# A change to a kernel

A Trainium2 kernel in raw Bass. Each change is traced through the code before it is run; then its result is given, and at the end why.

## The inputs

From the reference program:

~~~python
kernel_name = 'mk_cond_resid_d2_seqx_r2_f672d7'
_drawn_inputs = setup_inputs
def setup_inputs(seed: int=0):
    np.random.seed(seed)
    _w = jnp.asarray
    def _rec_inputs():
        import jax
        import jax.numpy as jnp
        _rk = jax.random.key(seed)
        x = -0.000125 + 0.9999 * jax.random.normal(jax.random.fold_in(_rk, 1), (16, 512, 512), jnp.float32)
        _lenS = 512 - jax.random.randint(jax.random.fold_in(_rk, 7), (16,), 0, max(1, 512 // 4) + 1, jnp.int32)
        _lenS2 = 512 - jax.random.randint(jax.random.fold_in(_rk, 8), (16,), 0, max(1, 512 // 4) + 1, jnp.int32)
        cond_1024 = -0.00493535 + 1.00056 * jax.random.normal(jax.random.fold_in(_rk, 11), (16, 512), jnp.float32)
        return (x, cond_1024)
    x, cond_1024 = _rec_inputs()
    def _L0_cond_setup():
        import jax, jax.numpy as jnp
        import numpy as np
        import math
        N, T, D, H = (64, 256, 512, 512)
        key = jax.random.key(seed)
        k1, k2, k3, k4 = jax.random.split(key, 4)
        x = jax.random.normal(k1, (N, T, D), dtype=jnp.float32)
        h0 = jax.random.normal(k2, (N, H), dtype=jnp.float32)
        Wx = jax.random.normal(k3, (D, 4 * H), dtype=jnp.float32) / math.sqrt(D)
        Wh = jax.random.normal(k4, (H, 4 * H), dtype=jnp.float32) / math.sqrt(H)
        b = jnp.zeros((4 * H,), dtype=jnp.float32)
        return {'x': x, 'h0': h0, 'Wx': Wx, 'Wh': Wh, 'b': b}
    _L0_cond_all = _L0_cond_setup()
    _L0_cond_in = {k: v for k, v in _L0_cond_all.items() if k in ('Wx', 'Wh', 'b')}
    del _L0_cond_all
    def _L1_cond_setup():
        import jax, jax.numpy as jnp
        import numpy as np
        N, T, D, H = (128, 256, 512, 512)
        key = jax.random.key(seed)
        k1, k2, k3, k4 = jax.random.split(key, 4)
        x = jax.random.normal(k1, (N, T, D), dtype=jnp.float32)
        h0 = jax.random.normal(k2, (N, H), dtype=jnp.float32)
        Wx = jax.random.normal(k3, (D, H), dtype=jnp.float32) / np.sqrt(D)
        Wh = jax.random.normal(k4, (H, H), dtype=jnp.float32) / np.sqrt(H)
        b = jnp.zeros((H,), dtype=jnp.float32)
        return {'x': x, 'h0': h0, 'Wx': Wx, 'Wh': Wh, 'b': b}
    _L1_cond_all = _L1_cond_setup()
    _L1_cond_in = {k: v for k, v in _L1_cond_all.items() if k in ('Wx', 'Wh', 'b')}
    del _L1_cond_all
    return {'x': x, 'cond_1024': cond_1024, 'L0_cond_Wx': _L0_cond_in['Wx'], 'L0_cond_Wh': _L0_cond_in['Wh'], 'L0_cond_b': _L0_cond_in['b'], 'L1_cond_Wx': _L1_cond_in['Wx'], 'L1_cond_Wh': _L1_cond_in['Wh'], 'L1_cond_b': _L1_cond_in['b']}
def setup_inputs(seed=0):
    import zlib
    import numpy as np
    out = dict(_drawn_inputs(seed))
    spreads = {'L0_cond_b': (0.0, 0.1), 'L1_cond_b': (0.0, 0.1)}
    factors = {}
    for name, (base, spread) in spreads.items():
        noise = np.random.default_rng([zlib.crc32(name.encode()), seed]).standard_normal(out[name].shape)
        drawn = base * np.exp(spread * noise) if base else spread * noise
        out[name] = jnp.asarray(drawn.astype(out[name].dtype))
    for name, factor in factors.items():
        out[name] = (out[name] * factor).astype(out[name].dtype)
    return out
~~~

## The kernel

This version passes the check below.

~~~python
from contextlib import ExitStack
import numpy as np
import concourse.bass as bass
from concourse import mybir
BATCH, STEPS, DIM = 16, 512, 512
P = 128
SUB = DIM // P
QUADS, QUAD = 4, 32
GATES = 4
HALVES = 2
SUBH = SUB // HALVES
BLOCKS = GATES * SUB
BLOCKSH = BLOCKS // HALVES
COLS, COLSH = BLOCKS * QUAD, BLOCKSH * QUAD
COLS1 = SUB * QUAD
CHUNK = 16
CHUNKS = STEPS // CHUNK
GROUP = 8
GROUPS = STEPS // GROUP
PAIR = 2
PAIRS = STEPS // PAIR
SPAN = 2 * PAIR
SPANS, PER_CHUNK = STEPS // SPAN, CHUNK // SPAN
UNITS_OF_PART = (0, 4, 7, 11, 14)
SLOTS = SPAN * SPANS - 5
Y0_PAIRS = 4
LAG = 4
H_SCALE = 2.0 ** 15
CELL = SUB * BATCH
CELLH = CELL // HALVES
fp32, fp16, i32 = mybir.dt.float32, mybir.dt.float16, mybir.dt.int32
ALU = mybir.AluOpType
ACT = mybir.ActivationFunctionType
def residual_lstm_rnn(nc, xT, h0T, wx0, wh0, b0, wx1, wh1, b1, yT):
    with ExitStack() as ctx:
        def sb(name, shape, dt=fp32):
            return ctx.enter_context(nc.sbuf_tensor(name, shape, dt))
        def pb(name):
            return ctx.enter_context(nc.psum_tensor(name, [P, 512], fp32))
        def sem(name):
            return ctx.enter_context(nc.semaphore(name))
        wx0_sb = sb("wx0_sb", [P, SUB, QUADS, COLS])
        wh0_sb = sb("wh0_sb", [P, SUB, QUADS, COLS])
        wx1_sb = sb("wx1_sb", [P, SUB, QUADS, COLS1])
        wh1_sb = sb("wh1_sb", [P, SUB, QUADS, COLS1])
        wh0_part = [sb(f"wh0_part{i}", [P, SUB, QUADS, COLS], fp16) for i in range(2)]
        wh1_parts = sb("wh1_parts", [P, SUB, QUADS, SUB, 2, QUAD], fp16)
        wx0_sums = sb("wx0_sums", [P, 4, SUBH, QUADS, COLSH])
        b0_sb, b1_sb = sb("b0_sb", [P, COLS]), sb("b1_sb", [P, COLS1])
        b0_diff = sb("b0_diff", [P, COLSH])
        zeros = sb("zeros", [P, 512], fp16)
        largest_slice, largest_slice1 = sb("largest_slice", [P, SUB]), sb("largest_slice1", [P, SUB])
        largest = [sb(f"largest{l}", [P, 1]) for l in range(2)]
        largest_all = [sb(f"largest_all{l}", [P, 1]) for l in range(2)]
        power = [sb(f"power{l}", [P, 1]) for l in range(2)]
        w_scale = [sb(f"w_scale{l}", [P, 1]) for l in range(2)]
        unscale = [sb(f"unscale{l}", [P, 1]) for l in range(2)]
        partition = sb("partition", [P, 1], i32)
        odd = sb("odd", [P, 1], i32)
        mask, mask_half = sb("mask", [P, PAIR]), sb("mask_half", [P, PAIR])
        mask_scaled = [sb(f"mask_scaled{l}", [P, PAIR]) for l in range(2)]
        h_first = sb("h_first", [P, SUB, 2 * BATCH])
        h0_parts = sb("h0_parts", [P, SUB, 2 * BATCH], fp16)
        h1_parts = sb("h1_parts", [P, SUB, 2 * BATCH], fp16)
        x_sb = sb("x_sb", [P, 2, SUB, CHUNK, BATCH])
        x_sums = sb("x_sums", [P, 2, 4, SUBH, PER_CHUNK, PAIR * BATCH])
        v_sb = sb("v_sb", [P, COLSH])
        c22_sb = [sb(f"c22_sb{i}", [P, COLSH]) for i in range(2)]
        y0 = sb("y0", [P, Y0_PAIRS, SUB, PAIR, BATCH])
        y1 = sb("y1", [P, 2, SUB, GROUP, BATCH])
        turned0 = sb("turned0", [P, HALVES, BLOCKSH, 2 * BATCH])
        gates_cell = sb("gates_cell", [P, HALVES, GATES + 1, CELLH])
        uv = sb("uv", [P, HALVES, 2, CELLH])
        o_scaled = sb("o_scaled", [P, HALVES, CELLH])
        h0_full = sb("h0_full", [P, CELL])
        pre0_sb, tanh_c_sb = sb("pre0_sb", [P, BLOCKSH * BATCH]), sb("tanh_c_sb", [P, CELLH])
        rec1_low, rec1_sum = sb("rec1_low", [P, SUB, QUAD]), sb("rec1_sum", [P, SUB, QUAD])
        turned1 = sb("turned1", [P, SUB, 2 * BATCH])
        pre1 = sb("pre1", [P, CELL])
        h1_full = sb("h1_full", [P, CELL])
        rec0_first_ps, rec0_second_ps = [pb(f"rec0_first_ps{parity}") for parity in range(2)], pb("rec0_second_ps")
        in0_ps, c1_ps = [pb(f"in0_ps{i}") for i in range(2)], pb("c1_ps")
        rnn_ps, gate_ps = pb("rnn_ps"), pb("gate_ps")
        rec1_ps = rnn_ps[:, 0:2 * COLS1]
        rec1_by_part = rec1_ps.rearrange("p (b w c) -> p b w c", w=2, c=QUAD)
        in1_ps = [rnn_ps[:, (i + 2) * COLS1:(i + 3) * COLS1] for i in range(2)]
        pre0 = [gate_ps[:, 0:BLOCKSH * BATCH], pre0_sb[:, :]]
        z_ps, v_ps = ([in0_ps[i][:, lo:lo + COLSH] for i in range(2)] for lo in (0, COLSH))
        c11_ps, c12_ps = c1_ps[:, 0:COLSH], c1_ps[:, COLSH:COLS]
        tanh_c = [gate_ps[:, BLOCKSH * BATCH:BLOCKSH * BATCH + CELLH], tanh_c_sb[:, :]]
        wx0_in = [sem(f"wx0_in{k}") for k in range(SUB)]
        wh0_in = [sem(f"wh0_in{k}") for k in range(SUB)]
        wh1_in, wx1_in, b0_in, b1_in, h_in = (sem(n) for n in ("wh1_in", "wx1_in", "b0_in", "b1_in", "h_in"))
        x_in = [sem(f"x_in{i}") for i in range(2)]
        y1_out = [sem(f"y1_out{i}") for i in range(2)]
        zeroed, h_zeroed, cell_zeroed, numbered = sem("zeroed"), sem("h_zeroed"), sem("cell_zeroed"), sem("numbered")
        banks_begun, b0_doubled, wh0_doubled, wx0_doubled = (
            sem("banks_begun"), sem("b0_doubled"), sem("wh0_doubled"), sem("wx0_doubled"))
        prep, largest_done, reduced, masked, scaled = (
            sem("prep"), sem("largest_done"), sem("reduced"), sem("masked"), sem("scaled"))
        w_high, w_low = sem("w_high"), sem("w_low")
        def sem_by_half(name):
            return [sem(f"{name}_{half}") for half in range(HALVES)]
        wx0_summed, x_summed, b0_diff_done = sem("wx0_summed"), sem("x_summed"), sem("b0_diff_done")
        first_biased, first_done = sem("first_biased"), sem("first_done")
        slot_done, z_biased, v_biased, c11_begun = sem("slot_done"), sem("z_biased"), sem("v_biased"), sem("c11_begun")
        v_copied, c12_begun, c22_done = sem("v_copied"), sem("c12_begun"), sem("c22_done")
        seed0_done = sem_by_half("seed0_done")
        rec0_done, turned0_done, pre0_done = (sem_by_half(n) for n in ("rec0_done", "turned0_done", "pre0_done"))
        gates_done, uv_done, cell_done = (sem_by_half(n) for n in ("gates_done", "uv_done", "cell_done"))
        o_scaled_done, tanh_c_done = sem_by_half("o_scaled_done"), sem_by_half("tanh_c_done")
        h0_full_done, h0_ready = sem_by_half("h0_full_done"), sem_by_half("h0_ready")
        y0_done = sem("y0_done")
        in1_biased, in1_done, seed1_done = sem("in1_biased"), sem("in1_done"), sem("seed1_done")
        rec1_done, turned1_done, pre1_done = sem("rec1_done"), sem("turned1_done"), sem("pre1_done")
        rec1_copied, rec1_summed = sem("rec1_copied"), sem("rec1_summed")
        h1_full_done, h1_high, h1_ready, y1_done = (
            sem("h1_full_done"), sem("h1_high"), sem("h1_ready"), sem("y1_done"))
        def rec0_ps(t, half):
            return (rec0_second_ps if half else rec0_first_ps[t % 2])[:, 0:COLSH]
        def slots_until(t):
            return min(t, SLOTS - 1) + 2
        def loads(v):
            return 16 * (v // 2 + 1)
        def g_columns(tile):
            return tile.rearrange("p q (h c) -> p (q h) c", h=HALVES)[:, :, COLSH - SUBH * QUAD:COLSH]
        END = STEPS + LAG + 1
        block = ctx.enter_context(nc.Block())
        @block.sync
        def _(sp):
            sp.dma_start(b0_sb[:, :], b0).then_inc(b0_in, 16)
            for k in range(SUB):
                sp.dma_start(wh0_sb[:, k], wh0[:, k]).then_inc(wh0_in[k], 16)
            sp.dma_start(x_sb[:, 0], xT[0]).then_inc(x_in[0], 16)
            sp.dma_start(b1_sb[:, :], b1).then_inc(b1_in, 16)
            sp.wait_ge(h_zeroed, 1)
            sp.dma_start(h_first[:, :, 0:BATCH], h0T).then_inc(h_in, 16)
            for k in range(SUB):
                sp.dma_start(wx0_sb[:, k], wx0[:, k]).then_inc(wx0_in[k], 16)
            sp.dma_start(wh1_sb[:, :], wh1).then_inc(wh1_in, 16)
            sp.dma_start(wx1_sb[:, :], wx1).then_inc(wx1_in, 16)
            sp.dma_start(x_sb[:, 1], xT[1]).then_inc(x_in[1], 16)
            for t in range(LAG + 1, END):
                v = t // CHUNK
                if t % CHUNK == 0 and v + 1 < CHUNKS:
                    sp.wait_ge(y0_done, t)
                    sp.wait_ge(slot_done, slots_until(t - 6))
                    sp.dma_start(x_sb[:, (v + 1) % 2], xT[v + 1]).then_inc(x_in[(v + 1) % 2], 16)
                s = t - LAG - 1
                if s % GROUP == GROUP - 1:
                    slot = s // GROUP % 2
                    sp.wait_ge(y1_done, s + 1)
                    sp.dma_start(yT[s // GROUP], y1[:, slot]).then_inc(y1_out[slot], 16)
            for slot in range(2):
                sp.wait_ge(y1_out[slot], 16 * GROUPS // 2)
        @block.gpsimd
        def _(pool):
            nc.gpsimd.memset(zeros[:, :], 0.0).then_inc(zeroed, 1)
            nc.gpsimd.memset(h_first[:, :, :], 0.0).then_inc(h_zeroed, 1)
            nc.gpsimd.memset(gates_cell[:, :, GATES], 0.0).then_inc(cell_zeroed, 1)
            nc.gpsimd.iota(partition[:, :], [[0, 1]], 0, 1).then_inc(numbered, 1)
            def reduce_largest(l):
                pool.wait_ge(largest_done, l + 1)
                nc.gpsimd.partition_all_reduce(largest_all[l][:, :], largest[l][:, :], P,
                                               bass.bass_isa.ReduceOp.max).then_inc(reduced, 1)
            def sum_x(v, i):
                x = x_sb[:, v % 2].rearrange("p k (g r t) n -> p r k g (t n)", g=PER_CHUNK, r=2)
                a11, a12, a21, a22 = x[:, 0, 0:SUBH], x[:, 0, SUBH:SUB], x[:, 1, 0:SUBH], x[:, 1, SUBH:SUB]
                sums = x_sums[:, v % 2]
                if i == 0:
                    pool.wait_ge(x_in[v % 2], loads(v))
                    if v >= 2:
                        pool.wait_ge(slot_done, slots_until((v - 1) * CHUNK - 6))
                if i in (1, 3):
                    pool.wait_ge(x_summed, 4 * v + i)
                out, one, op, other = ((sums[:, 0], a21, ALU.add, a22), (sums[:, 1], sums[:, 0], ALU.subtract, a11),
                                       (sums[:, 2], a11, ALU.subtract, a21), (sums[:, 3], a12, ALU.subtract, sums[:, 1]))[i]
                nc.gpsimd.tensor_tensor(out, one, other, op).then_inc(x_summed, 1)
            def sum_wx0(i):
                b11, b12 = wx0_sb[:, 0:SUBH, :, 0:COLSH], wx0_sb[:, 0:SUBH, :, COLSH:COLS]
                b21, b22 = wx0_sb[:, SUBH:SUB, :, 0:COLSH], wx0_sb[:, SUBH:SUB, :, COLSH:COLS]
                if i < 2:
                    pool.wait_ge(wx0_doubled, SUBH * (i + 1))
                if i in (1, 3):
                    pool.wait_ge(wx0_summed, i)
                one, other = ((b12, b11), (b22, wx0_sums[:, 0]), (b22, b12), (b21, wx0_sums[:, 1]))[i]
                nc.gpsimd.tensor_tensor(wx0_sums[:, i], one, other, ALU.subtract).then_inc(wx0_summed, 1)
            pool.wait_ge(b0_doubled, 1)
            nc.gpsimd.tensor_tensor(b0_diff[:, :], b0_sb[:, COLSH:COLS], b0_sb[:, 0:COLSH], ALU.subtract).then_inc(b0_diff_done, 1)
            for i in range(4):
                sum_x(0, i)
            reduce_largest(0)
            for i in range(4):
                sum_wx0(i)
            reduce_largest(1)
            for t in range(STEPS):
                v, c = divmod(t, CHUNK)
                if 3 <= c < 7 and v + 1 < CHUNKS:
                    pool.wait_ge(rec0_done[0], t + 1)
                    sum_x(v + 1, c - 3)
        @block.tensor
        def _(pe):
            def tiles(out, states, weights):
                for q in range(QUADS):
                    last = nc.tensor.matmul(out[QUAD * q:QUAD * (q + 1)], states, weights(q), start=False, stop=True,
                                            tile_position=(0, QUAD * q), skip_group_check=True)
                return last
            def begin_banks():
                pe.wait_ge(zeroed, 1)
                for bank in (*in0_ps, c1_ps, rnn_ps, *rec0_first_ps, rec0_second_ps):
                    for q in range(QUADS):
                        last = nc.tensor.matmul(bank[QUAD * q:QUAD * (q + 1), :], zeros[:, 0:2 * BATCH], zeros[:, :],
                                                start=True, stop=True, tile_position=(0, QUAD * q))
                last.then_inc(banks_begun, 1)
            def x_pair(g, second, k):
                v, c = divmod(SPAN * g, CHUNK)
                c += PAIR if second else 0
                return x_sb[:, v % 2, k, c:c + PAIR].rearrange("p t n -> p (t n)")
            def x_sum(g, i, k):
                return x_sums[:, g // PER_CHUNK % 2, i, k, g % PER_CHUNK]
            def wx0_block(k_half, half):
                return lambda k, q: wx0_sb[:, k_half * SUBH + k, q, half * COLSH:(half + 1) * COLSH]
            def wx0_sum(i):
                return lambda k, q: wx0_sums[:, i, k, q]
            def sums_ready(g, i):
                pe.wait_ge(x_summed, 4 * (g // PER_CHUNK) + i + 1)
                if g == 1:
                    pe.wait_ge(wx0_summed, i + 1)
            def first_span():
                pe.wait_ge(x_in[0], 16)
                pe.wait_ge(first_biased, 1)
                for k_half in range(HALVES):
                    for n, (out, second, half) in enumerate(((c11_ps, 0, 0), (c12_ps, 0, 1), (z_ps[0], 1, 0), (v_ps[0], 1, 1))):
                        for k in range(SUBH):
                            if n == 0:
                                pe.wait_ge(wx0_doubled, k_half * SUBH + k + 1)
                            last = tiles(out, x_pair(0, second, k_half * SUBH + k),
                                         lambda q: wx0_block(k_half, half)(k, q))
                last.then_inc(first_done, 1)
            def units(g, first, end):
                z = z_ps[g % 2]
                products = (
                    (z, lambda k: x_pair(g, 0, k), wx0_block(0, 0)),
                    (v_ps[g % 2], lambda k: x_sum(g, 0, k), wx0_sum(0)),
                    (z, lambda k: x_sum(g, 1, k), wx0_sum(1)),
                    (c11_ps, lambda k: x_pair(g, 0, SUBH + k), wx0_block(1, 0)),
                    (z, lambda k: x_sum(g, 2, k), wx0_sum(2)),
                    (c12_ps, lambda k: x_sum(g, 3, k), wx0_block(1, 1)),
                    (z, lambda k: x_pair(g, 1, SUBH + k), wx0_sum(3)),
                )
                sum_of = {1: 0, 2: 1, 4: 2, 5: 3}
                for u in range(first, end):
                    j, k = divmod(u, 2)
                    if k == 0:
                        if j == 0 and g % PER_CHUNK == 0:
                            pe.wait_ge(x_in[g // PER_CHUNK % 2], loads(g // PER_CHUNK))
                        if j in sum_of:
                            sums_ready(g, sum_of[j])
                    out, states, weights = products[j]
                    last = tiles(out, states(k), lambda q: weights(k, q))
                last.then_inc(slot_done, 1)
            def first_recurrent0():
                for half in range(HALVES):
                    pe.wait_ge(seed0_done[half], 1)
                    for k in range(SUB):
                        last = tiles(rec0_ps(0, half), h_first[:, k],
                                     lambda q: wh0_sb[:, k, q, half * COLSH:(half + 1) * COLSH])
                    last.then_inc(rec0_done[half], 1)
            def recurrent0(t):
                def group(half, k, part):
                    cols = slice(half * COLSH, (half + 1) * COLSH)
                    return tiles(rec0_ps(t, half), h0_parts[:, k], lambda q: wh0_part[part][:, k, q, cols])
                pe.wait_ge(seed0_done[0], t + 1)
                pe.wait_ge(h0_ready[0], t)
                for k in range(SUBH):
                    for part in range(2):
                        group(0, k, part)
                pe.wait_ge(seed0_done[1], t + 1)
                group(1, 0, 0)
                pe.wait_ge(h0_ready[1], t)
                for k in range(SUBH, SUB):
                    for part in range(2):
                        last = group(0, k, part)
                last.then_inc(rec0_done[0], 1)
                for k in range(SUB):
                    for part in range(0 if k else 1, 2):
                        last = group(1, k, part)
                last.then_inc(rec0_done[1], 1)
            def input1(r, half):
                pe.wait_ge(in1_biased, r + 1)
                pe.wait_ge(y0_done, PAIR * (r + 1))
                for k in (range(SUB - 1, SUB) if half else range(SUB - 1)):
                    last = tiles(in1_ps[r % 2], y0[:, r % Y0_PAIRS, k].rearrange("p t n -> p (t n)"), lambda q: wx1_sb[:, k, q])
                if half == HALVES - 1:
                    last.then_inc(in1_done, 1)
            def recurrent1(s):
                if s:
                    pe.wait_ge(h1_ready, s)
                for k in range(SUB):
                    if s:
                        last = tiles(rec1_ps, h1_parts[:, k], lambda q: wh1_parts[:, k, q].rearrange("p b w c -> p (b w c)"))
                    else:
                        last = tiles(rec1_by_part[:, :, 0], h_first[:, k], lambda q: wh1_sb[:, k, q])
                last.then_inc(rec1_done, 1)
            begin_banks()
            first_span()
            units(1, 0, 2)
            for t in range(STEPS + LAG):
                if t == 0:
                    pe.wait_ge(h_in, 16)
                    pe.wait_ge(wh0_doubled, SUB)
                    first_recurrent0()
                    pe.wait_ge(seed0_done[0], 2)
                    pe.wait_ge(c11_begun, 1)
                    units(1, 2, UNITS_OF_PART[2])
                elif t < STEPS:
                    if t == 1:
                        pe.wait_ge(w_low, 1)
                    recurrent0(t)
                    if t < SLOTS:
                        g, part = divmod(t + 5, SPAN)
                        pe.wait_ge(seed0_done[0], t + 2)
                        if part == 0:
                            pe.wait_ge(z_biased, g - 1)
                        elif part == 1:
                            pe.wait_ge(c11_begun, g)
                        elif part == 2:
                            pe.wait_ge(c12_begun, g)
                        else:
                            pe.wait_ge(c22_done, g)
                            if g + 1 < SPANS:
                                pe.wait_ge(v_biased, g)
                        units(g, UNITS_OF_PART[part], UNITS_OF_PART[part + 1])
                s = t - LAG
                if s >= 0:
                    pe.wait_ge(seed1_done, s + 1)
                    if s % 2 and s // 2 + 2 < PAIRS:
                        pe.wait_ge(in1_biased, s // 2 + 3)
                if 2 <= t < STEPS:
                    if t == 2:
                        pe.wait_ge(wx1_in, 16)
                    r, half = divmod(t - 2, PAIR)
                    input1(r, half)
                elif t == STEPS:
                    for half in range(HALVES):
                        input1(PAIRS - 1, half)
                if s == 0:
                    pe.wait_ge(wh1_in, 16)
                    recurrent1(0)
                elif s > 0:
                    if s == 1:
                        pe.wait_ge(w_low, 2)
                    recurrent1(s)
        @block.vector
        def _(dve):
            def abs_max(out, in_):
                return nc.vector.tensor_reduce(out, in_, mybir.AxisListType.X, ALU.max, apply_absolute_value=True)
            def flat(tile):
                return tile.rearrange("p q c -> p (q c)")
            for k in range(SUB):
                dve.wait_ge(wh0_doubled, k + 1)
                last = abs_max(largest_slice[:, k:k + 1], flat(wh0_sb[:, k]))
            last.then_inc(prep, 1)
            dve.wait_ge(prep, 1)
            abs_max(largest[0][:, :], largest_slice[:, :]).then_inc(largest_done, 1)
            dve.wait_ge(numbered, 1)
            nc.vector.tensor_scalar(odd[:, :], partition[:, :], 4, 1, ALU.logical_shift_right,
                                    ALU.bitwise_and).then_inc(prep, 1)
            dve.wait_ge(prep, 2)
            nc.vector.tensor_copy(mask[:, 1:2], odd[:, :]).then_inc(prep, 1)
            dve.wait_ge(prep, 3)
            nc.vector.tensor_scalar(mask[:, 0:1], mask[:, 1:2], -1.0, 1.0, ALU.mult, ALU.add).then_inc(masked, 1)
            def find_scale(l, done):
                dve.wait_ge(reduced, l + 1)
                nc.vector.tensor_scalar(largest_all[l][:, :], largest_all[l][:, :], 2.0 ** -90, None,
                                        ALU.max).then_inc(prep, 1)
                dve.wait_ge(prep, done + 1)
                nc.vector.tensor_scalar(power[l][:, :].bitcast(i32), largest_all[l][:, :].bitcast(i32), 0x7F800000, None,
                                        ALU.bitwise_and).then_inc(prep, 1)
                dve.wait_ge(prep, done + 2)
                nc.vector.tensor_scalar(w_scale[l][:, :].bitcast(i32), power[l][:, :].bitcast(i32), -1.0,
                                        float((2 * 127 + 14) << 23), ALU.mult, ALU.add).then_inc(prep, 1)
                dve.wait_ge(prep, done + 3)
                dve.wait_ge(masked, 1)
                nc.vector.tensor_scalar(mask_scaled[l][:, :], mask[:, :], w_scale[l][:, :], H_SCALE / (l + 1), ALU.mult, ALU.mult)
                if l == 1:
                    nc.vector.tensor_scalar(mask_half[:, :], mask[:, :], 0.5, None, ALU.mult)
                nc.vector.tensor_scalar(unscale[l][:, :], power[l][:, :], (0.5 if l == 0 else 1.0) * 2.0 ** -14 / H_SCALE, None,
                                        ALU.mult).then_inc(scaled, 1)
                dve.wait_ge(scaled, l + 1)
                return done + 3
            def low_part(w32, l, high, low, high_done):
                dve.wait_ge(w_high, high_done)
                return nc.vector.scalar_tensor_tensor(low, w32, w_scale[l][:, :], high, ALU.mult, ALU.subtract)
            done = find_scale(0, 3)
            for k in range(SUB):
                for q in range(QUADS):
                    last = low_part(wh0_sb[:, k, q], 0, wh0_part[0][:, k, q], wh0_part[1][:, k, q], k * QUADS + q + 1)
            last.then_inc(w_low, 1)
            def rnn_largest():
                dve.wait_ge(wh1_in, 16)
                for k in range(SUB):
                    last = abs_max(largest_slice1[:, k:k + 1], flat(wh1_sb[:, k]))
                last.then_inc(prep, 1)
                dve.wait_ge(prep, done + 1)
                abs_max(largest[1][:, :], largest_slice1[:, :]).then_inc(largest_done, 1)
            def rnn_low_parts():
                for k in range(SUB):
                    w32 = wh1_sb[:, k].rearrange("p q (b c) -> p (q b) c", c=QUAD)
                    high, low = (wh1_parts[:, k, :, :, w].rearrange("p q b c -> p (q b) c") for w in range(2))
                    last = low_part(w32, 1, high, low, SUB * QUADS + k + 1)
                last.then_inc(w_low, 1)
            def slices(ap):
                return ap.rearrange("p (s n) -> p s n", n=BATCH)
            def turn0(half, t):
                dve.wait_ge(rec0_done[half], t + 1)
                nc.vector.transpose(turned0[:, half].rearrange("p b n -> p (b n)"),
                                    rec0_ps(t, half)).then_inc(turned0_done[half], 1)
            def add0(half, n):
                dve.wait_ge(turned0_done[half], n)
                nc.vector.tensor_tensor(slices(pre0[half]), turned0[:, half, :, 0:BATCH], turned0[:, half, :, BATCH:],
                                        ALU.add).then_inc(pre0_done[half], 1)
            def begin_c12(g, t):
                dve.wait_ge(slot_done, slots_until(t - 1))
                dve.wait_ge(v_copied, g)
                dve.wait_ge(seed0_done[1], t + 1)
                nc.vector.tensor_tensor(c12_ps, z_ps[g % 2], v_sb[:, :], ALU.add).then_inc(c12_begun, 1)
            def finish_c22(g, t):
                dve.wait_ge(slot_done, slots_until(t - 1))
                if g >= 2:
                    dve.wait_ge(seed0_done[1], SPAN * (g - 1))
                nc.vector.tensor_tensor(c22_sb[g % 2][:, :], z_ps[g % 2], v_sb[:, :], ALU.add).then_inc(c22_done, 1)
            def gate_products(half, n):
                dve.wait_ge(gates_done[half], n)
                nc.vector.scalar_tensor_tensor(uv[:, half], gates_cell[:, half, 0:2], 1.0, gates_cell[:, half, 3:5],
                                               ALU.add, ALU.mult).then_inc(uv_done[half], 1)
            def cell(half, n):
                dve.wait_ge(uv_done[half], n)
                nc.vector.scalar_tensor_tensor(gates_cell[:, half, GATES], uv[:, half, 1], 0.5, uv[:, half, 0],
                                               ALU.mult, ALU.add).then_inc(cell_done[half], 1)
            def state_cols(half):
                return slice(half * CELLH, (half + 1) * CELLH), slice(half * SUBH, (half + 1) * SUBH)
            def state_high(half, n):
                cols, subs = state_cols(half)
                dve.wait_ge(tanh_c_done[half], n)
                nc.vector.tensor_tensor(h0_parts[:, subs, 0:BATCH], slices(o_scaled[:, half]), slices(tanh_c[half]), ALU.mult)
            def state_full(half, n):
                cols, subs = state_cols(half)
                nc.vector.tensor_tensor(h0_full[:, cols], o_scaled[:, half], tanh_c[half],
                                        ALU.mult).then_inc(h0_full_done[half], 1)
            def state_low(half, n):
                cols, subs = state_cols(half)
                dve.wait_ge(h0_full_done[half], n)
                nc.vector.tensor_tensor(h0_parts[:, subs, BATCH:], slices(h0_full[:, cols]), h0_parts[:, subs, 0:BATCH],
                                        ALU.subtract).then_inc(h0_ready[half], 1)
            def add_y0(t):
                v = t // CHUNK
                if t % CHUNK == 0:
                    dve.wait_ge(x_in[v % 2], loads(v))
                nc.vector.scalar_tensor_tensor(y0[:, t // PAIR % Y0_PAIRS, :, t % PAIR], slices(h0_full[:, :]), 1.0 / H_SCALE,
                                               x_sb[:, v % 2, :, t % CHUNK], ALU.mult, ALU.add).then_inc(y0_done, 1)
            def sum1(s):
                dve.wait_ge(rec1_copied, s + 1)
                nc.vector.tensor_tensor(rec1_sum[:, :, :], rec1_by_part[:, :, 0], rec1_low[:, :, :],
                                        ALU.add).then_inc(rec1_summed, 1)
            def turn1(s):
                dve.wait_ge(rec1_summed, s + 1)
                nc.vector.transpose(turned1[:, :].rearrange("p b n -> p (b n)"),
                                    rec1_sum[:, :].rearrange("p b c -> p (b c)")).then_inc(turned1_done, 1)
            def add1(s):
                dve.wait_ge(turned1_done, s + 1)
                nc.vector.tensor_tensor(slices(pre1[:, :]), turned1[:, :, 0:BATCH], turned1[:, :, BATCH:],
                                        ALU.add).then_inc(pre1_done, 1)
            def state1_high(s):
                dve.wait_ge(h1_full_done, s + 1)
                nc.vector.tensor_scalar(h1_parts[:, :, 0:BATCH], slices(h1_full[:, :]), H_SCALE, None,
                                        ALU.mult).then_inc(h1_high, 1)
            def state1_low(s):
                dve.wait_ge(h1_high, s + 1)
                nc.vector.scalar_tensor_tensor(h1_parts[:, :, BATCH:], slices(h1_full[:, :]), H_SCALE, h1_parts[:, :, 0:BATCH],
                                               ALU.mult, ALU.subtract).then_inc(h1_ready, 1)
            def add_y1(s):
                slot = s // GROUP % 2
                if s % GROUP == 0 and s >= 2 * GROUP:
                    dve.wait_ge(y1_out[slot], 16 * (s // GROUP // 2))
                nc.vector.tensor_tensor(y1[:, slot, :, s % GROUP], y0[:, s // PAIR % Y0_PAIRS, :, s % PAIR],
                                        slices(h1_full[:, :]), ALU.add).then_inc(y1_done, 1)
            for t in range(END):
                n, s = t + 1, t - LAG - 1
                lstm, rnn = t < STEPS, s >= 0
                g, part = divmod(t + 5, SPAN)
                if t == 0:
                    rnn_largest()
                    dve.wait_ge(cell_zeroed, 1)
                if rnn:
                    sum1(s)
                    turn1(s)
                if lstm:
                    if t < SLOTS and part == 2:
                        begin_c12(g, t)
                    elif t < SLOTS and part == 3:
                        finish_c22(g, t)
                    turn0(0, t)
                if rnn:
                    add1(s)
                if lstm:
                    add0(0, n)
                    turn0(1, t)
                    add0(1, n)
                    gate_products(0, n)
                    cell(0, n)
                if rnn:
                    state1_high(s)
                    state1_low(s)
                if lstm:
                    gate_products(1, n)
                    state_high(0, n)
                    cell(1, n)
                    state_full(0, n)
                    state_low(0, n)
                    state_high(1, n)
                    state_full(1, n)
                    state_low(1, n)
                if rnn:
                    add_y1(s)
                if lstm:
                    add_y0(t)
                if t == 2:
                    find_scale(1, done + 1)
                elif t == 3:
                    rnn_low_parts()
        @block.scalar
        def _(act):
            def double(tile):
                return nc.scalar.activation(tile, tile, ACT.Copy, scale=2.0)
            def bias_z(g):
                return nc.scalar.activation(z_ps[g % 2], b0_sb[:, 0:COLSH], ACT.Copy)
            def bias_v(g):
                return nc.scalar.activation(v_ps[g % 2], b0_diff[:, :], ACT.Copy)
            def copy_v(g):
                if g >= 2:
                    act.wait_ge(c22_done, g - 1)
                nc.scalar.activation(v_sb[:, :], v_ps[g % 2], ACT.Copy).then_inc(v_copied, 1)
            def begin_c11(g):
                return nc.scalar.activation(c11_ps, z_ps[g % 2], ACT.Copy)
            def bias1(r):
                nc.scalar.activation(in1_ps[r % 2], b1_sb[:, :], ACT.Copy).then_inc(in1_biased, 1)
            def flat(tile):
                return tile.rearrange("p q c -> p (q c)")
            def high_part(w32, l, high):
                nc.scalar.activation(high, w32, ACT.Copy, scale=w_scale[l][:, :]).then_inc(w_high, 1)
            def seed0(half, t):
                g, part = divmod(t, SPAN)
                source = ((c11_ps, c12_ps) if part < PAIR else (z_ps[g % 2], c22_sb[g % 2][:, :]))[half]
                if half == 0 and t >= 2:
                    act.wait_ge(turned0_done[0], t - 1)
                if half == 1 and t >= 1:
                    act.wait_ge(turned0_done[1], t)
                own = (mask_scaled[0] if t else mask)[:, t % PAIR:t % PAIR + 1]
                return nc.scalar.activation(rec0_ps(t, half), source, ACT.Copy, scale=own).then_inc(seed0_done[half], 1)
            def in1_by_part(i):
                return in1_ps[i].rearrange("p (b w c) -> p b w c", w=1, c=QUAD).broadcast_to([P, SUB, 2, QUAD])
            def seed1(s):
                act.wait_ge(in1_done, s // PAIR + 1)
                if s:
                    act.wait_ge(rec1_summed, s)
                own = (mask_scaled[1] if s else mask_half)[:, s % PAIR:s % PAIR + 1]
                nc.scalar.activation(rec1_by_part, in1_by_part(s // PAIR % 2), ACT.Copy, scale=own).then_inc(seed1_done, 1)
            def copy_low1(s):
                act.wait_ge(rec1_done, s + 1)
                nc.scalar.activation(rec1_low[:, :, :], rec1_by_part[:, :, 1], ACT.Copy).then_inc(rec1_copied, 1)
            def tanh1(s):
                act.wait_ge(pre1_done, s + 1)
                nc.scalar.activation(h1_full[:, :], pre1[:, :], ACT.Tanh,
                                     scale=unscale[1][:, :] if s else 1.0).then_inc(h1_full_done, 1)
            def gates(half, t):
                act.wait_ge(pre0_done[half], t + 1)
                nc.scalar.activation(gates_cell[:, half, 0:GATES].rearrange("p g n -> p (g n)"), pre0[half],
                                     ACT.Tanh, scale=unscale[0][:, :] if t else 0.5).then_inc(gates_done[half], 1)
            def o_half(half, t):
                act.wait_ge(gates_done[half], t + 1)
                nc.scalar.activation(o_scaled[:, half], gates_cell[:, half, 2], ACT.Copy, bias=H_SCALE / 2,
                                     scale=H_SCALE / 2).then_inc(o_scaled_done[half], 1)
            def tanh_cell(half, t):
                act.wait_ge(cell_done[half], t + 1)
                nc.scalar.activation(tanh_c[half], gates_cell[:, half, GATES], ACT.Tanh,
                                     scale=0.5).then_inc(tanh_c_done[half], 1)
            act.wait_ge(b0_in, 16)
            double(g_columns(b0_sb[:, :].rearrange("p (q c) -> p q c", q=1))).then_inc(b0_doubled, 1)
            for k in range(SUB):
                act.wait_ge(wh0_in[k], 16)
                double(g_columns(wh0_sb[:, k])).then_inc(wh0_doubled, 1)
            act.wait_ge(banks_begun, 1)
            act.wait_ge(b0_doubled, 1)
            for out, cols in ((c11_ps, 0), (c12_ps, COLSH), (z_ps[0], 0)):
                nc.scalar.activation(out, b0_sb[:, cols:cols + COLSH], ACT.Copy)
            nc.scalar.activation(v_ps[0], b0_sb[:, COLSH:COLS], ACT.Copy)
            bias_z(1)
            act.wait_ge(b0_diff_done, 1)
            bias_v(1).then_inc(first_biased, 1)
            act.wait_ge(b1_in, 16)
            for r in range(2):
                bias1(r)
            high_parts = [(k, q) for k in range(SUB) for q in range(QUADS)]
            for k in range(SUB):
                act.wait_ge(wx0_in[k], 16)
                double(g_columns(wx0_sb[:, k])).then_inc(wx0_doubled, 1)
                act.wait_ge(scaled, 1)
                for j, q in high_parts[2 * k:2 * k + 2]:
                    high_part(wh0_sb[:, j, q], 0, wh0_part[0][:, j, q])
            for j, q in high_parts[2 * SUB:2 * SUB + 3]:
                high_part(wh0_sb[:, j, q], 0, wh0_part[0][:, j, q])
            act.wait_ge(masked, 1)
            act.wait_ge(first_done, 1)
            seed0(0, 0)
            seed0(1, 0)
            nc.scalar.activation(c22_sb[0][:, :], v_ps[0], ACT.Copy)
            for j, q in high_parts[2 * SUB + 3:]:
                high_part(wh0_sb[:, j, q], 0, wh0_part[0][:, j, q])
            for t in range(END):
                s = t - LAG
                g, part = divmod(t + 5, SPAN)
                ahead = t < SLOTS
                if t < STEPS:
                    act.wait_ge(slot_done, slots_until(t - 1))
                    if t:
                        seed0(1, t)
                if s >= 1:
                    copy_low1(s - 1)
                if t < STEPS:
                    if ahead and part == 2:
                        copy_v(g)
                    if t + 1 < STEPS:
                        seed0(0, t + 1)
                    if part == 0 and g < SPANS:
                        act.wait_ge(seed0_done[0], t + 2)
                        bias_z(g).then_inc(z_biased, 1)
                    elif part == 1 and ahead:
                        act.wait_ge(seed0_done[0], t + 2)
                        begin_c11(g).then_inc(c11_begun, 1)
                    elif part == 3 and g + 1 < SPANS:
                        bias_v(g + 1).then_inc(v_biased, 1)
                if t == 3:
                    act.wait_ge(scaled, 2)
                    for k in range(SUB):
                        high_part(wh1_sb[:, k].rearrange("p q (b c) -> p (q b) c", c=QUAD), 1,
                                  wh1_parts[:, k, :, :, 0].rearrange("p q b c -> p (q b) c"))
                if 0 <= s < STEPS:
                    seed1(s)
                if t < STEPS:
                    gates(0, t)
                if s >= 1:
                    tanh1(s - 1)
                if t < STEPS:
                    o_half(0, t)
                    gates(1, t)
                    tanh_cell(0, t)
                if s >= 0 and s % 2 and s // 2 + 2 < PAIRS:
                    act.wait_ge(seed1_done, s + 1)
                    bias1(s // 2 + 2)
                if t < STEPS:
                    o_half(1, t)
                    tanh_cell(1, t)
def kernel(x, cond_1024, L0_cond_Wx, L0_cond_Wh, L0_cond_b, L1_cond_Wx, L1_cond_Wh, L1_cond_b):
    import concourse.bacc as bacc
    from concourse.bass_utils import run_bass_kernel_spmd
    def laid(a, shape, order):
        return np.ascontiguousarray(np.asarray(a).reshape(shape).transpose(order))
    def gates(a):
        a = np.asarray(a)
        return a.reshape(*a.shape[:-1], GATES, HALVES, SUBH * P).swapaxes(-3, -2).reshape(a.shape)
    def in_tiles(w, blocks):
        return laid(w, (SUB, P, blocks, QUADS, QUAD), (1, 0, 3, 2, 4)).reshape(P, SUB, QUADS, blocks * QUAD)
    def on_rows(b, blocks):
        return np.repeat(laid(b, (blocks, QUADS, QUAD), (1, 0, 2)).reshape(QUADS, blocks * QUAD), QUAD, axis=0)
    arrays = {
        "xT": laid(x, (BATCH, CHUNKS, CHUNK, SUB, P), (1, 4, 3, 2, 0)),
        "h0T": laid(cond_1024, (BATCH, SUB, P), (2, 1, 0)),
        "wx0": in_tiles(gates(L0_cond_Wx), BLOCKS),
        "wh0": in_tiles(gates(L0_cond_Wh), BLOCKS),
        "b0": on_rows(gates(L0_cond_b), BLOCKS),
        "wx1": in_tiles(L1_cond_Wx, SUB),
        "wh1": in_tiles(L1_cond_Wh, SUB),
        "b1": on_rows(L1_cond_b, SUB),
    }
    nc = bacc.Bacc("TRN2", target_bir_lowering=False, num_devices=1)
    args = [nc.dram_tensor(n, a.shape, mybir.dt.from_np(a.dtype), kind="ExternalInput").ap() for n, a in arrays.items()]
    out = nc.dram_tensor("yT", (GROUPS, P, SUB, GROUP, BATCH), fp32, kind="ExternalOutput").ap()
    residual_lstm_rnn(nc, *args, out)
    r = run_bass_kernel_spmd(nc, [arrays], core_ids=[0])
    y = np.asarray(r.results[0]["yT"])
    return np.ascontiguousarray(y.transpose(4, 0, 3, 2, 1)).reshape(BATCH, STEPS, DIM)
~~~

## The check

Each version is built for the chip and then run in the instruction-level simulator with its race detector on. The run must end, and the outputs must be finite and agree with the reference within bounds. A version can fail by a data race, a semaphore race, a deadlock, NaN or inf, wrong values, a read of memory that it has not written, or a refusal by the build. The simulator fills memory that was never written with NaN and refuses most reads of bytes that still belong to an earlier tile.

## Change 1, to the kernel above

~~~diff
--- before.py
+++ after.py
@@ -494,12 +494,14 @@
                     dve.wait_ge(cell_zeroed, 1)
                 if rnn:
                     sum1(s)
+                if lstm and t < SLOTS:
+                    if part == 2:
+                        begin_c12(g, t)
+                    elif part == 3:
+                        finish_c22(g, t)
+                if rnn:
                     turn1(s)
                 if lstm:
-                    if t < SLOTS and part == 2:
-                        begin_c12(g, t)
-                    elif t < SLOTS and part == 3:
-                        finish_c22(g, t)
                     turn0(0, t)
                 if rnn:
                     add1(s)
@@ -508,9 +510,11 @@
                     turn0(1, t)
                     add0(1, n)
                     gate_products(0, n)
+                if rnn:
+                    state1_high(s)
+                if lstm:
                     cell(0, n)
                 if rnn:
-                    state1_high(s)
                     state1_low(s)
                 if lstm:
                     gate_products(1, n)
@@ -520,10 +524,10 @@
                     state_low(0, n)
                     state_high(1, n)
                     state_full(1, n)
-                    state_low(1, n)
                 if rnn:
                     add_y1(s)
                 if lstm:
+                    state_low(1, n)
                     add_y0(t)
                 if t == 2:
                     find_scale(1, done + 1)
@@ -628,15 +632,17 @@
                 if s >= 1:
                     copy_low1(s - 1)
                 if t < STEPS:
-                    if ahead and part == 2:
-                        copy_v(g)
                     if t + 1 < STEPS:
                         seed0(0, t + 1)
+                    if t == 1:
+                        copy_v(1)
                     if part == 0 and g < SPANS:
                         act.wait_ge(seed0_done[0], t + 2)
                         bias_z(g).then_inc(z_biased, 1)
                     elif part == 1 and ahead:
                         act.wait_ge(seed0_done[0], t + 2)
+                        if g > 1:
+                            copy_v(g)
                         begin_c11(g).then_inc(c11_begun, 1)
                     elif part == 3 and g + 1 < SPANS:
                         bias_v(g + 1).then_inc(v_biased, 1)
~~~

### Trace

1. The hunks, in order.
- Vector loop, top: `begin_c12(g, t)` and `finish_c22(g, t)` move from after `turn1(s)` to between `sum1(s)` and `turn1(s)`. They touch `in0_ps`, `c1_ps`, `v_sb`, `c22_sb`, `c12_begun` and `c22_done`.
- Vector, middle: `state1_high(s)` moves ahead of `cell(0, n)`. It touches `h1_parts`, `h1_full` and `h1_high`.
- Vector, end: `state_low(1, n)` moves behind `add_y1(s)`. It touches `h0_parts`, `h0_full` and `h0_ready[1]`.
- Scalar loop: `copy_v(g)` moves from part 2 to part 1, just before `begin_c11(g)`. For g = 1 it stays at t = 1 but follows `seed0(0, 2)`. It touches `v_ps`, `v_sb` and `v_copied`.

2. Count `slot_done`. `units(1, 0, 2)` gives 1, the call at t = 0 gives 2, and the call at step t gives t + 2. The scalar wait `slots_until(t - 1)` is t + 1, so at step t the units of step t − 1 have finished.

3. Is v complete when `copy_v(g)` reads it one step sooner? `UNITS_OF_PART = (0, 4, 7, 11, 14)` puts units 0 to 3 in part 0. Product 1, the v product, is units 2 and 3. For g = 2, part 0 is t = 3 and part 1 is t = 4; the scalar wait at t = 4 is 5, reached by the units of t = 3. Middle trip g = 64: part 0 at t = 251, copy at t = 252, wait 253, met by t = 251. Last trip g = 127: part 0 at t = 503, copy at t = 504, wait 505. Complete in all three.

4. Why g = 1 is separate: at t = 0, `divmod(5, 4)` is (1, 1), and only units 0 and 1 have run, so v is unfinished. The `g > 1` test skips it there. `if t == 1: copy_v(1)` runs after the wait for `slot_done` 2, which covers `units(1, 2, 7)`. Each g from 1 to 127 is copied exactly once, so `v_copied` equals g after `copy_v(g)`, as `begin_c12` expects.

5. Could TensorE write bank `in0_ps[g % 2]` during the new read? The Trainium skill's PSUM page makes two engines on one bank and quadrant a collision even at different columns. Part 1 units 4 and 5 write z in that bank, but PE first runs `pe.wait_ge(c11_begun, g)`. That increment is on `begin_c11`, behind `copy_v` on the scalar queue, which the same skill's PSUM page describes as strict FIFO; `begin_c11` itself reads that same bank after it. FIFO issue alone would be thin evidence of completion, but `first_biased` carries several earlier activations in the same manner, and part 2's `c12_begun` depends explicitly on `v_copied`. For the exact part 1 pair, the ordering is the in-order scalar stream ending in `c11_begun`. For g = 1, the z writes at t = 1 wait for `c12_begun` 1, and `begin_c12` waits for `v_copied` 1, so that trip has an explicit chain.

6. Does VectorE use that bank at the same time? During part 1 of g its latest reads are of z of g − 1, the other bank. `begin_c12(g)` waits for `v_copied` g, then reads the bank. During part 2 the scalar `seed0(0, t + 1)` at t = 4m + 1 reads `z_ps[m % 2]` while g = m + 1. Different banks.

7. Is `v_sb` overwritten while still needed? `copy_v(g)` for g ≥ 2 keeps `act.wait_ge(c22_done, g - 1)`. The last reader of the old `v_sb` is `finish_c22(g - 1)`, which sits at part 3, two steps before. For g = 2 that is t = 2 against the copy at t = 4. That wait closes the write-after-read, and its target lies two vector steps back, so it adds no cycle.

8. Scalar reads of `c22_sb` carry no wait of their own in `seed0`. For group m, `seed0(1, 4m + 2)` reads it; `copy_v(m + 1)` now waits for `c22_done` m at t = 4m instead of 4m + 1, still earlier. For m = 127 there is no further copy, but PE at t = 506 waits `c22_done` 127 before its units, and the scalar engine waits for that slot (508) at later steps. Ordered.

9. `begin_c12` earlier: it keeps waits on `slot_done`, `v_copied` and `seed0_done[1]` t + 1. The last guards the old `c12_ps`, read by `seed0(1, t)` at t % 4 = 1. In bank `c1_ps`, PE unit 6 ran at t − 1 and is counted; unit 7 waits for `c12_begun`. The scalar's next seed reads z. No collision in `c1_ps` remains.

10. Could the earlier vector waits deadlock? `begin_c12` at t needs scalar `seed0(1, t)`, `copy_low1(t - 5)` and, at t = 1, `seed0(0, 2)`. The last waits for `turned0_done[0]` ≥ 1, from vector step 0. `copy_low1` needs `rec1_done` from PE step t − 1. Neither needs `turn1` of step t. Scalar `seed1` waits for `rec1_summed`, which `sum1` has already given. `finish_c22` needs only PE's step t − 1 and an old seed. The queue drains.

11. `state1_high(s)` before `cell(0, n)`: it waits for `h1_full_done`, from scalar `tanh1`. That stands after `gates(0, t)` and before `o_half` and `tanh_cell(0, t)`, so it never waits for `cell(0)`. Its input `pre1_done` comes from `add1`, earlier on VectorE; `gates(0)` needs `add0(0)`, also earlier. `h1_parts` is free, because `sum1` followed `rec1_copied`, which followed `rec1_done`. `state1_low` keeps its `h1_high` wait. For t from 512 to 516 only the rnn calls run, in valid order.

12. `state_low(1, n)` after `add_y1`: its `h0_full_done[1]` wait moves with it, and still precedes `add_y0`, which reads both halves of `h0_full`. `add_y1` reads `y0` at pair (t − 5)//2, two or three pairs behind t//2 among four slots, and `h1_full`, already waited for by `state1_high`; `add_y0`'s new write lands elsewhere. Its wait on `y1_out` concerns the group two earlier: at s = 16 it needs the first store, issued once `y1_done` is 8. Sync's x load at t = 16 waits for older steps only. So `h0_ready[1]` is delayed, not blocked. At t ≥ 512 only `add_y1` runs.

13. No value changes: operands, scales and dtypes are the same, and no new memory is used. The riskiest access is the earlier `copy_v` read of `v_ps`, closed by `slot_done` t + 1 before it and `c11_begun` after it, with `c22_done` guarding `v_sb`. No fault was found; the forecast is that the version will pass.

Verdict before the run: it passes the check (chance of passing: 91 in 100).

### Result

The version passed the check. It also gave the right result on a Trainium2 chip.

## Why change 1 passed

A near version failed with a data race:

~~~text
PsumBankConflict: PSUM bank conflict (core 0): PE WRITE(in0_ps1) and the earlier Activation READ(in0_ps1) both use PSUM bank 4, partitions 0-31, and nothing orders them: the earlier instruction is Activation instruction #39 and engine PE is only synchronized with Activation instructions through #38.
Prior Instruction I-79547 : ACT Activation out=[dt.float32@v_sb_set:[[256, 128], [1, 256]]] in=[dt.float32@in0_ps1_set+256:[[512, 128], [1, 256]], 0, 1, 0] func=ActivationFunctionType.Copy  update:S[v_copied]++1
[cut]
~~~

From that version to this one:

~~~diff
--- before.py
+++ after.py
@@ -635,4 +635,6 @@
                     if t + 1 < STEPS:
                         seed0(0, t + 1)
+                    if t == 1:
+                        copy_v(1)
                     if part == 0 and g < SPANS:
                         act.wait_ge(seed0_done[0], t + 2)
@@ -640,6 +642,7 @@
                     elif part == 1 and ahead:
                         act.wait_ge(seed0_done[0], t + 2)
+                        if g > 1:
+                            copy_v(g)
                         begin_c11(g).then_inc(c11_begun, 1)
-                        copy_v(g)
                     elif part == 3 and g + 1 < SPANS:
                         bias_v(g + 1).then_inc(v_biased, 1)
~~~

The change could most easily have broken at the earlier scalar read of `v_ps[g % 2]`, which shares a bank with `z_ps[g % 2]`. PE waits for `c11_begun` before it writes that bank again.

For g of 2 and more, `copy_v(g)` now stands before `begin_c11(g).then_inc(c11_begun, 1)`. The wait that releases PE therefore also covers the read.

For g = 1 that place would be t = 0, before units 2 and 3 have formed v. `if t == 1: copy_v(1)` puts the read behind the wait for `slot_done` 2. PE's next units wait for `c12_begun` 1, which `begin_c12` raises only after `v_copied` 1.

The near version had `copy_v(g)` behind `begin_c11(g)`. Counting the scalar engine's activations from 1, waits left out, `begin_c11(1)` at t = 0 is #38 and `copy_v(1)` is #39, exactly the message's numbers. `c11_begun` released PE through #38, and `units(1, 2, 7)` then wrote the bank. The write is likely unit 2's, into v itself, as that is PE's first write after the wait; the message as shown does not print its address.

The deciding rule is in the message: a semaphore orders the scalar queue only up to the instruction that raises it. The Trainium skill's PSUM page adds that two engines on one bank and quadrant collide, whatever the bytes.

The trace in hindsight. The forecast was right. Step 5 decided it, with steps 3 and 4 for when v is complete. 

Recounted: `slot_done` is t + 2 after PE's step t; copies for g = 2, 64 and 127 fall at t = 4, 252 and 504 against waits of 5, 253 and 505. Step 13's `c11_begun` closing line serves g of 2 and more; g = 1 rests on `v_copied` and `c12_begun`, as step 5 says.

Step 5 called FIFO issue thin evidence. The message's "through #38" shows that the checker takes an increment as covering earlier scalar instructions. The pass closes the deadlock questions of steps 10 to 12 for the checker; the chip gave the right result too.

To carry over. When a PSUM read moves around an instruction whose increment releases the bank's next writer, check that the read stands before that increment, and check the peeled first trip separately for both completed input and a later releasing wait.
